# A change to a kernel

A Trainium2 kernel in raw Bass. Each change is traced through the code before it is run; then its result is given, and at the end why.

## The inputs

The reference program's inputs, by name, type and shape:

~~~text
x: float32 [3125, 256]
src: int32 [53125]
dst: int32 [53125]
edge_type_16: int32 [53125]
L0_gnn_Wf: float32 [16, 256, 256]
L0_gnn_Wb: float32 [16, 256, 256]
L0_gnn_loop_weight: float32 [256, 256]
L0_gnn_forward_bias: float32 [256]
L0_gnn_backward_bias: float32 [256]
L0_gnn_self_bias: float32 [256]
L0_mix_ln1_w: float32 [256]
L0_mix_ln1_b: float32 [256]
L0_mix_Wx: float32 [256, 256]
L0_mix_bx: float32 [256]
L0_mix_Wq: float32 [32, 32]
L0_mix_Wk: float32 [32, 32]
L0_mix_Wv: float32 [32, 32]
L0_mix_Wo: float32 [256, 256]
L0_mix_bo: float32 [256]
L0_mix_ln2_w: float32 [256]
L0_mix_ln2_b: float32 [256]
L0_mix_W1: float32 [1024, 256]
L0_mix_b1: float32 [1024]
L0_mix_W2: float32 [256, 1024]
L0_mix_b2: float32 [256]
L0_ffn_Wr: float32 [256, 8]
L0_ffn_br: float32 [8]
L0_ffn_ln_g: float32 [8, 256]
L0_ffn_ln_b: float32 [8, 256]
L0_ffn_W1: float32 [8, 256, 1024]
L0_ffn_b1: float32 [8, 1024]
L0_ffn_W2: float32 [8, 1024, 256]
L0_ffn_b2: float32 [8, 256]
~~~

## The kernel

This version passes the check below. Parts that the changes do not touch are left out, as marked.

~~~python
import concourse.bass as bass
from concourse import mybir
N, C, E, R = 3125, 256, 53125, 16
P = 128
NT = 25
NP = NT * P
EC = 416
KC, CW = 13, 32
QB, QW = 2, 16
NQ, QK, HW = EC // 8, CW // 8, 8
NG = EC // QW
GK = NT * KC
# ... lines 13 to 15 left out
NX, TOPK = 8, 2
AUX = 12 + C
TE = (P * EC + NT * (P - 1)) // P
TX = (N * TOPK + NX * (P - 1)) // P
# ... lines 20 to 28 stand in the diff
C_ROW = C_TOK + NT
C_N = C_ROW + 1
# ... lines 31 to 46 left out
def half_constants(np):
    row = np.concatenate([np.repeat(np.arange(LT), QB), np.repeat(np.arange(P), QB), np.arange(TE)])
    return np.broadcast_to(row.astype(np.float16), (P, H_N))
class Engine:
    def __init__(self, e, ns, sem):
        self.e, self.ns, self.sem, self.n = e, ns, sem, 0
    def wait(self, sem, value):
        if value > 0:
            self.e.wait_ge(sem, value)
    def link(self, ins):
        ins.then_inc(self.sem, 1)
        self.n += 1
        self.e.wait_ge(self.sem, self.n)
    def mark(self, ins):
        ins.then_inc(self.sem, 1)
        self.n += 1
    def join(self):
        self.e.wait_ge(self.sem, self.n)
    def barrier(self, sem, n, parties=4):
        self.e.drain().then_inc(sem, 1)
        self.e.wait_ge(sem, parties * n)
# ... lines 68 to 70 left out
def build(nc, a, out):
    from contextlib import ExitStack
    ctx = ExitStack()
    ds = bass.ds
# ... lines 75 to 80 left out
    with ctx:
        def sb(name, cols, dt=f32, rows=P):
            return ctx.enter_context(nc.sbuf_tensor(name, [rows, cols], dt))
        nsem = [0]
        scope = []
        def sem(name, whole=False):
            nsem[0] += 1
            s_ = nc.alloc_semaphore(f"{name}_{nsem[0]}")
            if not whole:
                scope.append(s_)
            return s_
        def sems(name, n, whole=False):
            return [sem(f"{name}{i}", whole) for i in range(n)]
        def end_of_block():
# ... lines 95 to 102 stand in the diff
        small = sb("small", 860)
        ps = [ctx.enter_context(nc.psum_tensor(f"bank{i}", [P, 512], f32)) for i in range(8)]
# ... lines 105 to 107 left out
        def ar(off, n, rows=P):
            return arena[0:rows, off:off + n]
# ... lines 110 to 121 left out
        til, base, incl, gst = (sm(NT) for _ in range(4))
# ... lines 123 to 126 left out
        brow = sb("brow", 512, bf16, 96)
        rows_o = sb("rows_o", C, bf16, 96)
        rows_2 = sb("rows_2", C, bf16, 96)
        row_sel = sb("row_sel", P, bf16, 96)
        lw = sb("lw", 512)
        kmax = sb("kmax", C)
        Pm = sb("Pm", 512)
        gmap_b = sb("gmap_bwd", TE, i32, 64)
        s_v, s_a = sem("dve", True), sem("act", True)
# ... lines 136 to 140 left out
        vec, act, pe = nc.vector, nc.scalar, nc.tensor
# ... lines 142 to 145 left out
        def tile_stats(src, t):
            V.mark(vec.bn_stats(st[:, ds(t * 6, 6)], src[:, ds(t * C, C)]))
# ... lines 148 to 170 left out
        def first_norm(a0, a1, i):
# ... lines 172 to 177 left out
            V.mark(vec.tensor_tensor(d, me, mo, ALU.subtract))
# ... lines 179 to 201 left out
        def norm_apply(dst, t, src, m, r):
            return vec.tensor_scalar(dst, src[:, ds(t * C, C)], m[:, ds(t, 1)], r[:, ds(t, 1)],
                                     ALU.subtract, ALU.mult)
        def three_parts(rows, raw, part):
            for j in range(3):
# ... lines 207 to 210 left out
                if j < 2:
                    V.link(vec.tensor_tensor(raw, raw, part, ALU.subtract))
        L0 = 0
        F0 = 1248
        ACCF, IDXF = 880, 7305
        WM0 = IDXF + 2 * TE
# ... lines 217 to 226 stand in the diff
        sorts = (so_f, so_b)
        ei = [ar(L0 + j * EC, EC).bitcast(i32) for j in range(3)]
# ... lines 229 to 231 left out
        key16, so_f.place, so_f.ltile = (ar(h + 208 * j, 208).bitcast(f16) for j in range(3))
        so_f.vAB = ar(h + 624, 416).bitcast(f16)
        h += 1040
        so_f.hcst = ar(h, H_N // 2).bitcast(f16)
        h += H_N // 2
        so_f.eqL = ar(h, LT * QW // 2).bitcast(f16)
        h += LT * QW // 2
        AB0 = h
        so_f.AB = [ar(AB0 + j * LT * QW, LT * QW).bitcast(f16) for j in range(2)]
        h += 2 * LT * QW
        tile_ge = ar(h, TE, NT)
        so_f.G16 = [ar(h + j * TE // 2, TE // 2, LT).bitcast(f16) for j in range(2)]
        h += TE
        so_f.S16 = [ar(R2 + 8192 + j * TE // 2, TE // 2, LT).bitcast(f16) for j in range(2)]
        so_f.L1C = [ar(h + 2 * LT * j, 2 * LT) for j in range(2)]
        h += 4 * LT
        so_f.FT = [ar(h + P * j, P, LT).bitcast(f16) for j in range(2)]
        h += 2 * P
        assert h <= IDXF and ACCF >= 2 * TE and ACCF + NT * (C + 1) <= IDXF, h
        assert R2 + 8192 <= 32768, R2 + 8192
        so_f.ohP = [work[:, 1024 + 1024 * j:2048 + 1024 * j].bitcast(f16) for j in range(2)]
        so_f.w, so_f.acc = QW, (1, 2)
        h = R1 + 8192
        so_b.place, so_b.ltile = (ar(h + 208 * j, 208).bitcast(f16) for j in range(2))
        so_b.vAB = ar(h + 416, 416).bitcast(f16)
        h += 832
        so_b.hcst = ar(h, H_N // 2).bitcast(f16)
        h += H_N // 2
        so_b.G16 = [ar(h + j * TE // 2, TE // 2, LT).bitcast(f16) for j in range(2)]
        h += TE
        so_b.L1C = [ar(h + 2 * LT * j, 2 * LT) for j in range(2)]
        h += 4 * LT
        assert h <= R1 + NT * EC, h
        h = SPARE
        so_b.FT = [ar(h + P * j, P, LT).bitcast(f16) for j in range(2)]
        h += 2 * P
        so_b.eqL = ar(h, LT * HW // 2).bitcast(f16)
        h += LT * HW // 2
        so_b.AB = [ar(h + j * LT * HW, LT * HW).bitcast(f16) for j in range(2)]
# ... lines 271 to 277 stand in the diff
            x.iotaL, x.iotaP, x.iotaT = half_views(x.hcst)
        hit = ar(R1, NT * EC // 2).bitcast(f16)
# ... lines 280 to 288 left out
        placei = [work[32:33, 512:512 + TE].bitcast(i32), gmap_b[32:33, :]]
        code, neg, row_f = work[:, 1024:1232].bitcast(f16), work[:, 1232:1232 + EC], work[:, 1648:1648 + EC]
        BD, BDk, BDv = (ar(AB0 + j * P, P) for j in range(3))
        WX, WOT = ar(AB0 + 384, 512), ar(AB0 + 896, 512)
        wp1, rp1, hp1 = (ar(AB0 + 1408 + j * 2 * NT, 2 * NT).rearrange("p (v t) -> p v t", v=2) for j in range(3))
# ... lines 294 to 304 stand in the diff
        s_r1f = sem("hits_done")
        s_l1i, s_l1, s_l1c, s_l1t, s_ft, s_gk, s_l2, s_post = (sem(n) for n in
            ("onehots_in", "chunk_mm", "chunk_out", "chunk_T", "chunk_T_out", "tile_onehot", "slots_mm",
             "slots_out"))
        def edge_values(d):
            key, other = (ei[1], ei[0]) if d == 0 else (ei[0], ei[1])
            V.link(vec.tensor_single_scalar(tmp_i, key, P - 1, op=ALU.bitwise_and))
            V.link(ts(so_f.vAB[:, EC:2 * EC], tmp_i, 1.0, ALU.add))
# ... lines 313 to 315 left out
            V.link(vec.tensor_copy(so_f.vAB[:, 0:EC], tmp_h))
# ... lines 317 to 324 left out
        def edge_counts(d):
# ... lines 326 to 328 left out
            V.link(vec.tensor_tensor(ct[:, 1:GK], sr[:, 1:GK], sr[:, 0:GK - 1], ALU.subtract))
            vec.tensor_tensor(sr, sr, ct, ALU.subtract).then_inc(s_cnt, 1)
# ... lines 331 to 335 left out
        def edge_places(d):
# ... lines 337 to 339 left out
            V.link(vec.tensor_tensor(off, Ss, Tt, ALU.subtract))
# ... lines 341 to 368 left out
            while n > 1:
                lo, m = (n + 1) // 2, n // 2
# ... lines 371 to 397 left out
            ts(gmapi[d], ps[3][0:1, 0:TE], float(NT - 1), ALU.min, float(W), ALU.mult).then_inc(s_gmr, 1)
# ... lines 399 to 442 left out
        SLOTS = 8 * NT
        COUNT, FIRST = [38, 118], 69
        def halves(s):
            lo, hi = ((x - FIRST) * 3 // 2 for x in (s, s + 1))
# ... lines 447 to 518 left out
        def chunk_out(d, k, bank):
# ... lines 520 to 522 left out
            act.activation(sorts[d].L1C[kk % 2], ps[bank][:, 0:2 * LT], ACT.Copy).then_inc(s_l1c, 1)
        def chunk_T_out(d, k, bank):
# ... lines 525 to 527 left out
            act.activation(sorts[d].FT[kk % 2], ps[bank][0:LT, 0:2 * P], ACT.Copy).then_inc(s_ft, 1)
# ... lines 529 to 540 left out
        zk = [work[:, 1024 + j * W:1024 + (j + 1) * W] for j in range(3)]
# ... lines 542 to 544 left out
        s_xn, s_tp, s_xT, s_pj, s_po, s_lp, s_la = (sem(n) for n in
            ("xn_ready", "transposed", "transposes_out", "proj_mm", "proj_out", "loop_mm", "loop_added"))
        s_td = sems("table_dma", 4)
        s_xk, s_xl, s_xr = sems("xT_kept", 2), sems("xT_again", 2), sems("xT_for_loop", 2)
        s_var, s_root = sem("var"), sem("root")
        def evacuate(s):
# ... lines 551 to 553 left out
            act.activation(ar(STG0 + s % 8 * 512, 512), ps[4 + s % 2][:, :], ACT.Copy).then_inc(s_po, 1)
# ... lines 555 to 562 left out
        def store_banks(d, t, h):
            s = 8 * (d * NT + t) + 2 * h + 2
            S.e.wait_ge(s_po, s)
            S.e.dma_start(tv[d][ds(t * P, P), h * 1024:(h + 1) * 1024],
# ... lines 567 to 577 left out
        def loop_xT(t):
            S.e.wait_ge(s_pj, 2 * SLOTS)
            S.wait(s_lp, t - 1)
# ... lines 581 to 593 stand in the diff
        def gather(e, m):
            d, j = divmod(m, EC)
            if GS <= j < RING:
                G.wait(s_sm, d * TE + j - GS + 1)
            elif m >= RING:
# ... lines 599 to 605 stand in the diff
            vec.tensor_tensor(oh_all[:, b:b + 4, :], iota.unsqueeze(1).broadcast_to(four),
                              loc[n // TE][:, c:c + 4].unsqueeze(2).broadcast_to(four),
                              ALU.is_equal).then_inc(s_oh, 1)
        def sum_tile(e, n):
# ... lines 610 to 612 left out
            if j < EC:
                m = d * EC + j
                e.wait_ge(s_ga[m % GS], 16 * (m // GS + 1))
            if n % 4 == 0:
                e.wait_ge(s_oh, n // 4 + 1)
            if n == WIDE:
# ... lines 619 to 626 stand in the diff
            for n in range(lo, hi):
                sum_tile(e, n)
        column, place = {}, {}
        def load_places(n):
            t = n % TE
            _, at = nc.values_load_multi_w_load_instructions(
# ... lines 633 to 638 stand in the diff
                gmapi[n // TE][0:1, t:t + 4], engines=(vec.engine,), min_val=0, max_val=(NT - 1) * W,
                skip_runtime_bounds_check_because="edge_places clamps the tile to NT - 1 before it multiplies by W")
            column.update((n + i, v) for i, v in enumerate(at))
        def add_sums(e, lo, hi):
            for n in range(lo, hi):
# ... lines 644 to 646 left out
                e.wait_ge(s_sm, n + 1)
                V.wait(s_ac, n)
                to = acc[d][:, ds(column.pop(n), W)]
                vec.tensor_tensor(to, to, ps[sum_bank(n)][:, 0:W], ALU.add).then_inc(s_ac, 1)
                if n % 4 == 1 and n + 3 < 2 * TE:
                    load_columns(n + 3)
                if n % 4 == 3 and n + OHS - 3 < 2 * TE:
# ... lines 654 to 660 stand in the diff
        latest, user = {}, []
        for n_ in range(2 * TE):
            user.append(latest.get(sum_bank(n_)))
            latest[sum_bank(n_)] = n_
        M1E, KME, M2E, MCE, M3E, M4E = (TE + n for n in (111, 123, 162, 169, 215, 220))
        def rows_upto(t):
            return TE - LEFT + 8 * t if t <= 3 else TE + (M1E - TE) * (t - 3) // (NT - 3)
# ... lines 668 to 674 left out
            return M4E + fed * min(k, paced) // paced + DRIFT * max(0, min(k - paced, 12)) // 12
        def mlp_upto(i):
# ... lines 677 to 683 stand in the diff
        qin = [ar(TMP + 1024 + C * j, C) for j in range(4)]
        qT = [ar(TMP + 2048 + C * j, C) for j in range(2)]
# ... lines 686 to 688 left out
        assert TMP + 3072 <= R1 + NT * EC - 512
        W1T_off, W2T_off = STG0, STG0 + 2048
        z2 = [Pm[:, j * C:(j + 1) * C] for j in range(2)]
        s_z, s_zt, s_zT, s_kq, s_kqc, s_kmx, s_q, s_qe, s_mrow = (sem(n) for n in
            ("z_row", "z_transposed", "zT", "kq_mm", "kq_out", "kmax", "q_minus_max", "q_exp", "kq_row"))
        s_mdma = sems("kq_dma", 3)
        s_xp, s_xv, s_xa = (sem(n) for n in ("mixer_products", "mixer_vectors", "mixer_copies"))
# ... lines 696 to 698 left out
        s_ki, s_qi = sems("k_in", 4), sems("q_in", 4)
        s_ks, s_ke, s_km = (sem(n) for n in ("k_minus_max", "k_exp", "kz_mm"))
        s_qt, s_qc, s_at, s_h = sem("q_transposed"), sem("qT"), sem("attn_mm"), sem("h_out")
        TURNS = (NT + 1) // 2
        EARLY = 22
        s_nm, s_z2, s_z2t, s_zc, s_m1, s_gl, s_m2, s_ad, s_bi, s_w1 = (sem(n) for n in
            ("minus_mean", "z2", "z2_transposed", "z2T", "mlp1", "gelu", "mlp2", "mlp_added", "bias_in",
             "mlp_weights"))
        def in_fours(eng, step, after=None, job=None):
# ... lines 708 to 716 left out
        def bin_positions(key, cols, bins, pos, sets, s_cnt, s_tot, bank):
            c_, t_, l_, b_, i_, end = (x[:, 0:bins] for x in (cnt, tot, til, base, incl, ends))
            views = []
            for g0, g1, hit, run in sets:
# ... lines 721 to 724 left out
                V.link(vec.tensor_tensor(h3, key.unsqueeze(1).broadcast_to(shape),
                                         iota[:, g0:g1].unsqueeze(2).broadcast_to(shape), ALU.is_equal))
# ... lines 727 to 729 left out
                V.link(vec.tensor_tensor(c_[:, g0 + 1:g1], end[:, g0 + 1:g1], end[:, g0:g1 - 1], ALU.subtract))
# ... lines 731 to 739 left out
            V.link(vec.tensor_tensor(b_, i_, l_, ALU.subtract))
            V.link(ts(b_, b_, float(P), ALU.mult, -1.0, ALU.add))
            V.link(vec.tensor_tensor(b_, b_, bank[:, 0:bins], ALU.add))
            for n, (g0, g1, h3, r3) in enumerate(views):
                V.link(vec.tensor_tensor(b_[:, g0 + 1:g1], b_[:, g0 + 1:g1], end[:, g0:g1 - 1], ALU.subtract))
                V.link(vec.tensor_tensor(r3, r3, b_[:, g0:g1].unsqueeze(2).broadcast_to([P, g1 - g0, cols]),
# ... lines 746 to 757 left out
        wr, br = sm(2 * NX), sm(NX)
        wgt = sm(2 * NT)
        key52, pos52, place52, tile52 = (sm(2 * NT) for _ in range(4))
# ... lines 761 to 769 left out
        s_cs = sem("router_sums")
# ... lines 771 to 781 left out
        PG = 10
        ohr = ar(8192, 2 * NT * P)
        ohq = [xn[:, j * 2 * NT * TX:(j + 1) * 2 * NT * TX].rearrange("p (t v q) -> p t v q", v=2, q=TX)
               for j in range(2)]
# ... lines 786 to 792 stand in the diff
            ("token_T", "token_T_out", "logits", "token_rows", "out_rows"))
        s_c5, s_t5, s_d, s_dw = sem("counts"), sem("totals"), sem("difference"), sem("ratio")
        s_o5, s_q5, s_m5, s_sl = (sem(n) for n in ("place_onehots", "tile_onehots", "slot_mm", "slots"))
# ... lines 796 to 802 left out
        s_w1x = sems("expert_weights", 4)
        s_g7, s_a7 = sems("token_gather", 4), sems("expert_rows", AR)
        s_t7, s_x7, s_h7, s_c7, s_y7, s_o7, s_sc = (sem(n) for n in
# ... lines 806 to 814 left out
        with nc.Block() as block:
            @block.gpsimd
            def _(e):
                G.e = e
                e.wait_ge(s_gmr, 2)
# ... lines 820 to 825 stand in the diff
                for m in range(EC):
                    gather(e, m)
# ... lines 828 to 833 left out
                for i, t in enumerate(SHARED):
                    xt = X1[:, ds(t * C, C)]
# ... lines 836 to 870 left out
            def _(e):
                S.e = e
                e.dma_start(cst[:, :], a["cst"]).then_inc(ld, 16)
                for j in range(4):
                    for c in range(2):
                        e.dma_start(ar(R2 + c * 4096 + j * 1024, 1024),
                                    a["Wf"][c * P:(c + 1) * P, j * 1024:(j + 1) * 1024]).then_inc(ldw[j], 16)
                for j, (a0, a1) in enumerate(XG[1:]):
                    e.dma_start(X1[:, a0 * C:a1 * C].rearrange("p (t c) -> p t c", c=C),
                                a["x"][a0 * P:a1 * P, :].rearrange("(t p) c -> p t c", p=P)).then_inc(ldx[1 + j], 16)
# ... lines 881 to 887 stand in the diff
                        load_xT(NT)
                    for h in range(4):
                        store_banks(0, t, h)
                    if t == 2:
# ... lines 892 to 902 stand in the diff
                    if t + 1 < NT:
                        load_xT(NT + t + 1)
                    for h in range(4):
                        store_banks(1, t, h)
                for j in range(2):
# ... lines 908 to 913 stand in the diff
                    e.dma_start(ar(W1T_off + c * HID, HID), a["mW1T"][c * P:(c + 1) * P, :]).then_inc(s_w1, 16)
                for j in range(8):
                    e.dma_start(ar(W2T_off + j * C, C), a["mW2T"][j * P:(j + 1) * P, :]).then_inc(s_w1, 16)
                for j, k in enumerate(("fwd_b", "bwd_b")):
                    e.dma_start(rb[j], a[k].broadcast_to([P, C])).then_inc(s_bi, 16)
                for t in range(NT):
# ... lines 920 to 922 left out
                    e.dma_start(mixd[ds(t * P, P), :], kq[t % 3]).then_inc(s_mdma[t % 3], 16)
                    if t == 20:
                        for x in range(4):
                            e.wait_ge(s_mdma[x % 3], 16 * (x // 3 + 1))
                            e.dma_start(kin[x], mixd[ds(x * P, P), 0:C]).then_inc(s_ki[x], 16)
                for j in range(3):
                    e.wait_ge(s_mdma[j], 16 * len(range(j, NT, 3)))
                for t in range(4, NT):
                    S.wait(s_km, t - 3)
                    e.dma_start(kin[t % 4], mixd[ds(t * P, P), 0:C]).then_inc(s_ki[t % 4], 16)
                for t in range(NT):
                    S.wait(s_qt, t - 3)
                    e.dma_start(qin[t % 4], mixd[ds(t * P, P), C:2 * C]).then_inc(s_qi[t % 4], 16)
                e.wait_ge(s_w1, 160)
                e.wait_ge(s_bi, 32)
                e.wait_ge(s_ac, 2 * TE)
# ... lines 939 to 942 left out
                def output(x0, x1):
                    e.dma_start(ar(WE2 + x0 * 2048, (x1 - x0) * 2048).rearrange("p (x f) -> p x f", f=2048),
                                w2[:, x0:x1, :]).then_inc(s_wx, 16)
# ... lines 946 to 952 left out
                for t in range(0, NT, 5):
                    e.dma_start(out[t * P:(t + 5) * P, :].rearrange("(t p) c -> p t c", p=P),
                                X1[:, t * C:(t + 5) * C].rearrange("p (t c) -> p t c", c=C)).then_inc(s_od, 16)
                e.dma_start(out[NP:NP + P, :], X1[:, 0:C]).then_inc(s_od, 16)
                e.wait_ge(s_sl, 1)
                for u in range(UNITS):
                    x = e.value_load(gxi[0:1, first(u):first(u) + 1], min_val=0, max_val=NX - 1)
# ... lines 960 to 965 left out
                    e.dma_start(aux[u % AR].rearrange("p (x c) -> p x c", x=1), rows_x[:, ds(x, 1), :]).then_inc(
                        s_a7[u % AR], 16)
                    e.dma_start(w1b[u % 4].rearrange("p (x k h) -> p x k h", x=1, k=2),
                                w1[:, ds(x, 1), :, :]).then_inc(s_w1x[u % 4], 16)
                for j in range(4):
                    e.wait_ge(s_w1x[j], 16 * len(range(j, UNITS, 4)))
# ... lines 972 to 978 stand in the diff
                for m in (BD, BDk, BDv):
                    vec.memset(m, 0.0).then_inc(zbd, 1)
                e.wait_ge(ldx[0], 16)
                for t in range(*XG[0]):
                    tile_stats(X1, t)
                first_norm(0, 5, 1)
                for t in range(*XG[0]):
                    norm_apply(xn[:, ds(t * C, C)], t, X1, mean, rp1[:, 0, :]).then_inc(s_xn, 1)
                for j in range(1, 3):
                    e.wait_ge(ldx[j], 16)
                    for t in range(*XG[j]):
                        tile_stats(X1, t)
                first_norm(5, NT, 2)
# ... lines 992 to 1002 stand in the diff
                V.mark(vec.tensor_copy(Pm[:, :], ps[6][:, :]))
# ... lines 1004 to 1009 left out
                edge_places(0)
# ... lines 1011 to 1017 left out
                edge_places(1)
                V.mark(vec.memset(kmax[:, :], -3.0e38))
                e.wait_ge(s_pj, SLOTS)
                for n in range(0, OHS, 4):
# ... lines 1022 to 1028 stand in the diff
                    if s == SORTED:
# ... lines 1030 to 1039 stand in the diff
                    e.wait_ge(s_qe, t + 1)
                    V.link(vec.tensor_reduce(rsum, qv, AX.X, ALU.add))
                    V.link(vec.reciprocal(rsum, rsum))
                    vec.tensor_tensor(qv, qv, rsum.unsqueeze(2).broadcast_to([P, HEADS, HD]),
                                      ALU.mult).then_inc(s_mrow, 1)
                for t in range(NT):
# ... lines 1046 to 1051 left out
                    vec.tensor_tensor(qv, qv, rmax.unsqueeze(2).broadcast_to([P, HEADS, HD]),
                                      ALU.subtract).then_inc(s_q, 1)
                    if t == 3:
                        e.wait_ge(s_zb, 1)
# ... lines 1056 to 1069 left out
                def k_less(t):
                    e.wait_ge(s_ki[t % 4], 16 * (t // 4 + 1))
                    vec.tensor_tensor(kin[t % 4], kin[t % 4], kmb, ALU.subtract).then_inc(s_ks, 1)
# ... lines 1073 to 1082 left out
                for c in range(2):
                    V.link(vec.reciprocal(den[:, c:c + 1], ps[4 + c][:, C:W]))
# ... lines 1085 to 1127 left out
                e.wait_ge(s_ac, TE)
                e.wait_ge(s_la, NT)
                degrees(0)
                for i in range(TURNS):
# ... lines 1132 to 1138 left out
                    vec.tensor_tensor(pair, pair, xn[:, ds(i * 2 * C, nu * C)], ALU.add).then_inc(s_ad, 1)
                e.wait_ge(s_ac, 2 * TE)
# ... lines 1141 to 1143 left out
                def token_stats():
# ... lines 1145 to 1148 left out
                    V.link(vec.tensor_tensor(td, me, mo, ALU.subtract))
# ... lines 1150 to 1155 left out
                    V.link(vec.tensor_tensor(l23, spread(mean), csum.unsqueeze(1).broadcast_to([P, NT, NX]),
# ... lines 1157 to 1165 left out
                io = iota[:, 0:NX].unsqueeze(1).broadcast_to([P, NT, NX])
                def spread(v):
                    return v.unsqueeze(2).broadcast_to([P, NT, NX])
# ... lines 1169 to 1172 left out
                def bias_rows(t):
                    xt = X1[:, ds(t * C, C)]
                    V.mark(vec.scalar_tensor_tensor(xt, rb[1], whas[:, ds(t, 1)], xt, ALU.mult, ALU.add))
                bias_rows(0)
                for t in range(NT):
                    xt = X1[:, ds(t * C, C)]
# ... lines 1179 to 1182 left out
                    vec.scalar_tensor_tensor(xt, acc[1][:, ds(t * W, C)], winv[:, ds(t, 1)], xt,
# ... lines 1184 to 1186 left out
                    if t > 0:
                        e.wait_ge(s_xs, t)
                        tile_stats(X1, t - 1)
                e.wait_ge(s_xs, NT)
# ... lines 1191 to 1197 stand in the diff
                V.link(vec.tensor_tensor(lg3, lg3, br.unsqueeze(1).broadcast_to([P, NT, NX]), ALU.add))
                def first_max(src, top, idx):
# ... lines 1200 to 1207 left out
                vec.tensor_tensor(v2, v2, v1, ALU.subtract).then_inc(s_d, 1)
                vd2 = vd.unsqueeze(1).broadcast_to([P, 2, NT])
# ... lines 1210 to 1232 left out
                V.link(vec.tensor_tensor(even, til[:, 0:NX], odd, ALU.subtract))
                V.mark(vec.tensor_tensor_scan(pe_, even, even, 0.0, ALU.add, ALU.max))
                V.link(vec.tensor_tensor_scan(od_, odd, odd, 0.0, ALU.add, ALU.max))
                V.link(vec.scalar_tensor_tensor(sq_, od_, pe_[:, NX - 1:NX], odd, ALU.add, ALU.subtract))
                V.mark(ts(even, odd, -1000.0, ALU.mult, 1000.0, ALU.add))
                V.link(vec.tensor_tensor(ce_, ends_, sq_, ALU.subtract))
                V.mark(vec.tensor_tensor(pe_, pe_, even, ALU.add))
                V.link(ts(ce_, ce_, od_[:, NX - 1:NX], ALU.subtract, 1.0, ALU.subtract))
                V.link(vec.tensor_tensor(ce_, ce_, odd, ALU.mult))
                slots_ = cst[:, C_TILE:C_TILE + TX].unsqueeze(1).broadcast_to([P, NX, TX])
                def per_expert(x):
                    return x.unsqueeze(2).broadcast_to([P, NX, TX])
# ... lines 1245 to 1257 left out
                for j, c0, c1 in PIECES:
                    hit_, tok_ = ohq[j][:, c0:c1, 1, :], ohq[j][:, c0:c1, 0, :]
                    shape = [P, c1 - c0, TX]
                    lo, hi = j * NT + c0, j * NT + c1
# ... lines 1262 to 1297 left out
            def _(e):
                A.e = e
                e.dma_start(X1[:, 0:5 * C].rearrange("p (t c) -> p t c", c=C),
                            a["x"][0:5 * P, :].rearrange("(t p) c -> p t c", p=P)).then_inc(ldx[0], 16)
                first_root(0, 5, 1)
                def fold_load(j):
                    if j < 6:
                        o, i = ((lncol[:, 0:2], a["ln1w"]), (lncol[:, 2:4], a["ln1b"]), (lncol[:, 4:6], a["ln2w"]),
                                (lncol[:, 6:8], a["ln2b"]), (b1col, a["mb1"]), (bxcol, a["bx"]))[j]
                        e.dma_start(o, i).then_inc(ldf, 16)
                    elif j < 12:
# ... lines 1309 to 1311 left out
                        e.dma_start(o, i[cs, :]).then_inc(ldf, 16)
                    elif j < 24:
                        m, k = ((BD, "WqT"), (BDk, "WkT"), (BDv, "Wv"))[j % 3]
                        o = slice((j - 12) // 3 * HD, (j - 12) // 3 * HD + HD)
                        if j == 12:
                            e.wait_ge(zbd, 3)
                        e.dma_start(m[o, o], a[k]).then_inc(ldf, 16)
# ... lines 1319 to 1325 stand in the diff
                    act.activation(xT[n % 2], ps[0][:, 0:C], ACT.Copy).then_inc(s_xT, 1)
                transposes_out(0)
                for s in range(SLOTS):
# ... lines 1329 to 1335 left out
                    if s % 8 == 4 and s // 8 + 1 < NT:
                        transposes_out(s // 8 + 1)
# ... lines 1338 to 1343 stand in the diff
                                   scale=rstd2[:, ds(t, 1)]).then_inc(s_z, 1)
                def z_out(t):
# ... lines 1346 to 1358 left out
                def zeros(t):
                    for c in range(2500 * t, min(2500 * t + 2500, NT * W), 833):
                        n = min(833, NT * W - c, 2500 * t + 2500 - c)
                        A.mark(act.activation(acc[1][:, c:c + n], cst[:, 0:n], ACT.Copy, scale=0.0))
                    if t == 2:
                        A.join()
                        e.sem_inc(s_zb, 1)
                for t in range(NT):
# ... lines 1367 to 1370 left out
                    act.activation(kq[t % 3], ps[4 + t % 2][:, :], ACT.Copy).then_inc(s_kqc, 1)
# ... lines 1372 to 1392 left out
                act.activation(M, ps[4][:, :], ACT.Copy).then_inc(s_xa, 1)
                for t in range(NT):
                    e.wait_ge(s_qt, t + 1)
                    A.wait(s_at, t - 1)
                    act.activation(qT[t % 2], ps[t % 2][:, 0:C], ACT.Copy).then_inc(s_qc, 1)
                    if t == EARLY + 1:
                        late_root(0, EARLY, 3)
                def normalise_pair(i):
# ... lines 1401 to 1403 left out
                    for u in range(width(i)):
                        t = i * 2 + u
                        act.activation(z2[u], xn[:, ds(t * C, C)], ACT.Identity, scale=rstd[:, ds(t, 1)],
                                       bias=mean[:, ds(t, 1)]).then_inc(s_z2, 1)
# ... lines 1408 to 1428 left out
                def token_T_out(t):
                    e.wait_ge(s_xt, t + 1)
                    A.wait(s_lg, t - 3)
                    act.activation(xkT[t % 4], ps[4 + t % 4][:, 0:C], ACT.Copy).then_inc(s_xc, 1)
# ... lines 1433 to 1435 left out
                for i, t in enumerate(SHARED):
# ... lines 1437 to 1445 left out
                for t in range(NT):
                    act.activation(xn[:, ds(t * C, C)], X1[:, ds(t * C, C)], ACT.Identity, scale=rp[:, 1, t:t + 1],
# ... lines 1448 to 1457 left out
                for g in range(2 * NT // PG):
# ... lines 1459 to 1461 left out
                    oh = ohr[:, g * PG * P:(g + 1) * PG * P]
                    act.activation(oh, oh, ACT.Relu, scale=-1.0, bias=ones[:, 0:1]).then_inc(s_o5, 1)
# ... lines 1464 to 1473 left out
            def _(e):
# ... lines 1475 to 1481 stand in the diff
                                pe.matmul(ps[1 + i][:, m * C + c * P:m * C + (c + 1) * P],
                                          WX[:, c * C + i * P:c * C + (i + 1) * P], bd, start=True, stop=True)
                    for m, bd in enumerate((BDk, BD)):
                        for c in range(2):
                            pe.matmul(ps[3][0:96, m * C + c * P:m * C + (c + 1) * P],
                                      bxcol[:, c:c + 1].broadcast_to([P, 96]), bd, start=True, stop=True)
# ... lines 1488 to 1500 left out
                for s in range(SLOTS):
                    if s % 8 == 0:
                        e.wait_ge(s_xT, s // 8 + 1)
                    if s < 8 and s % 2 == 0:
                        e.wait_ge(ldw[s // 2], 32)
# ... lines 1506 to 1510 left out
                    sort_counts(e, s)
# ... lines 1512 to 1521 stand in the diff
                    if c == 0:
                        e.wait_ge(s_xl[(NT + t) % 2], 16 * (t // 2 + 1))
                    project(1, SLOTS + s)
                    late_sort_mm(e, s)
                    sums(e, forward_upto(s), forward_upto(s + 1))
# ... lines 1527 to 1541 left out
                e.wait_ge(s_po, 2 * SLOTS)
# ... lines 1543 to 1659 left out
                def token_transpose(t):
                    e.wait_ge(s_xs, t + 1)
                    T.wait(s_xc, t - 3)
                    for k in range(2):
# ... lines 1664 to 1670 stand in the diff
                last.then_inc(s_cs, 1)
                e.wait_ge(s_ac, 2 * TE)
                token_transpose(0)
                for t in range(NT):
# ... lines 1675 to 1677 left out
                    for k in range(2):
                        last = pe.matmul(ps[0][:, t * NX:(t + 1) * NX], xkT[t % 4][:, k * P:(k + 1) * P],
                                         wr[:, k * NX:(k + 1) * NX], start=(k == 0), stop=(k == 1))
# ... lines 1681 to 1691 left out
                e.wait_ge(s_wx, 2 * 16)
                def x_transpose(u):
                    T.wait(s_x7, 2 * u)
                    for i, t in enumerate(tiles(u)):
# ... lines 1696 to 1710 left out
                def layer2(u):
                    x = e.value_load(gxi[0:1, first(u):first(u) + 1], min_val=0, max_val=NX - 1)
                    for i, t in enumerate(tiles(u)):
                        T.wait(s_o7, t - 1)
                        for j in range(8):
                            e.wait_ge(s_c7, 8 * u + j + 1)
                            h = hT7[u % 2][:, j * C + i * P:j * C + (i + 1) * P]
                            last = pe.matmul(ps[5 + t % 2][:, 0:C], h, arena[:, ds(x * 2048 + (WE2 + j * C), C)],
# ... lines 1719 to 1765 left out
~~~

## The check

Each version is built for the chip and then run in the instruction-level simulator with its race detector on. The run must end, and the outputs must be finite and agree with the reference within bounds. A version can fail by a data race, a semaphore race, a deadlock, NaN or inf, wrong values, a read of memory that it has not written, or a refusal by the build. The simulator fills memory that was never written with NaN and refuses most reads of bytes that still belong to an earlier tile.

## Change 1, to the kernel above

~~~diff
--- before.py
+++ after.py
@@ -20,9 +20,12 @@
 PAIRS = (-(-N * TOPK // P) - NX + 1) // 2
 UNITS = PAIRS + TX - 2 * PAIRS
 EPS = 1e-5
+ARENA, OHS = 34780, 8
+HB, XL, XT = 6, 12 * C + 244, 12
 HALF = 1563
 f32, i32, i16, bf16, f16 = (mybir.dt.float32, mybir.dt.int32, mybir.dt.int16, mybir.dt.bfloat16,
                             mybir.dt.float16)
+f32r = mybir.dt.float32r
 ALU, ACT, AX = mybir.AluOpType, mybir.ActivationFunctionType, mybir.AxisListType
 C_ID, C_IOTA, C_TRI, C_ONE, C_VALID = 0, 128, 256, 384, 512
 C_TILE, C_PID, C_TOK = C_VALID + NT, C_VALID + NT + TE, C_VALID + NT + TE + 1
@@ -95,8 +98,11 @@
             nc.clear_and_free_semaphores(list(scope))
             scope.clear()
             nc.all_engine_barrier()
-        arena = sb("arena", 36232)
+        arena = sb("arena", ARENA)
+        with nc.sbuf_tensor("x_lead", [P, XL], f32), nc.sbuf_tensor("halves", [P, HB * (2 * C + 2)], f32r) as half_t:
+            pass
         X1 = sb("X1", NT * C)
+        onehot = sb("onehot", OHS * P, f32r)
         xn = sb("xn", NT * C)
         cst = sb("cst", C_N)
         work = sb("work", 3074)
@@ -217,10 +223,10 @@
         STG0 = WM0 + 1536
         R1 = STG0 + 4096
         R2 = R1 + NT * EC
-        RING, OHS, GS = 32, 8, 16
+        RING, GS = 32, 16
         W = C + 1
         DRIFT = NT - 1
-        SPARE = R2 + RING * W + OHS * P
+        SPARE = R2 + RING * W
         class Sort:
             pass
         so_f, so_b = Sort(), Sort()
@@ -271,7 +277,7 @@
         h += 2 * LT * HW
         so_b.S16 = [ar(h + j * TE // 2, TE // 2, LT).bitcast(f16) for j in range(2)]
         h += TE
-        assert h <= SPARE + 2320 <= 36232, h
+        assert h <= SPARE + 2320 <= ARENA, h
         so_b.ohP = [work[:, 1024 + 512 * j:1536 + 512 * j].bitcast(f16) for j in range(2)]
         so_b.w, so_b.acc = HW, (2, 3)
         for x in sorts:
@@ -294,11 +300,11 @@
         raw_rows = work[0:96, 1024:2304]
         part_rows = work[0:96, 2304:2944].bitcast(bf16)
         W_off = [R2, R1]
-        ld, lde, ldf, ldh, ldr, zbd = (sem(n) for n in
-            ("ld_const", "ld_edges", "ld_fold", "ld_half", "ld_rows", "zero"))
+        ld, lde, ldf, zbd = (sem(n) for n in
+            ("ld_const", "ld_edges", "ld_fold", "zero"))
         ldx = sems("ld_x", 3)
         XG = ((0, 5), (5, 15), (15, NT))
-        ldw, s_wb = sems("forward_weights", 4), sem("backward_weights")
+        ldw, s_wb = sems("forward_weights", 4), sem("weights_in")
         folded, s_pmo = sem("folded"), sem("fold_out")
         s_cnt, s_tot, s_ge, s_gm, s_gmr = (sem(n) for n in
             ("counts", "totals", "tiles_from", "bin_of_tile", "bin_of_tile_out"))
@@ -581,13 +587,17 @@
             S.e.dma_start(xT[t % 2], xTd[t * P:(t + 1) * P, :]).then_inc(s_xr[t % 2], 16)
         msg = [ar(R2 + j * W, W) for j in range(RING)]
         msg_ones = ar(R2, RING * W).rearrange("p (j w) -> p j w", w=W)[:, :, C]
-        oh = [ar(R2 + RING * W + j * P, P) for j in range(OHS)]
+        oh = [onehot[:, j * P:(j + 1) * P] for j in range(OHS)]
+        hi = [half_t[:, j * (C + 2):(j + 1) * (C + 2)] for j in range(HB)]
+        hi_ones = half_t[:, 0:HB * (C + 2)].rearrange("p (j w) -> p j w", w=C + 2)[:, :, C:C + 2]
+        lo = [half_t[:, HB * (C + 2) + j * C:HB * (C + 2) + (j + 1) * C] for j in range(HB)]
         msg_all = ar(R2, RING * W)
         acc = [ar(ACCF, NT * W), ar(R1, NT * W)]
         NARROW, SEG = (1, 6, 7), (2, 3, 6, 7)
         s_ga = sems("gather", GS)
-        s_oh, s_sm, s_ac, s_ones, s_zf, s_zb = (sem(n) for n in
-            ("onehots", "segment_mm", "accumulated", "ones_set", "zero_forward", "zero_backward"))
+        s_oh, s_sm, s_ac, s_ones, s_zf, s_zb, s_hi, s_lo, ldx_again = (sem(n) for n in
+            ("onehots", "segment_mm", "accumulated", "ones_set", "zero_forward", "zero_backward", "high_halves",
+             "low_halves", "ld_x_again"))
         def last_step(m):
             d, j = divmod(m, EC)
             return d * TE + min(j + DRIFT, TE - 1)
@@ -599,7 +609,7 @@
                 G.wait(s_sm, last_step(m - RING) + 1)
             e.indirect_dma_start(msg[m % RING][:, 0:C], None, table[d], bass.IndirectOffsetOnAxis(
                 ap=idx[d][:, j:j + 1], axis=0)).then_inc(s_ga[m % GS], 16)
-        oh_all = ar(R2 + RING * W, OHS * P).rearrange("p (j c) -> p j c", c=P)
+        oh_all = onehot[:, :].rearrange("p (j c) -> p j c", c=P)
         four = [P, 4, P]
         def onehots(n):
             b, c = n % OHS, n % TE
@@ -619,8 +629,15 @@
                 e.wait_ge(s_post, 2)
             if user[n] is not None:
                 e.wait_ge(s_ac, user[n] + 1)
-            pe.matmul(ps[sum_bank(n)][:, 0:W], oh[n % OHS], msg_all[:, ds(place.pop(n), W)],
-                      start=True, stop=True).then_inc(s_sm, 1)
+            if n in rank:
+                i = rank[n]
+                e.wait_ge(s_lo, i + 1)
+                pe.matmul(ps[sum_bank(n)][:, 0:C + 2], oh[n % OHS], hi[i % HB], start=True, stop=False)
+                pe.matmul(ps[sum_bank(n)][:, 0:C], oh[n % OHS], lo[i % HB], start=False, stop=True).then_inc(s_sm, 1)
+                place.pop(n)
+            else:
+                pe.matmul(ps[sum_bank(n)][:, 0:W], oh[n % OHS].bitcast(f32), msg_all[:, ds(place.pop(n), W)],
+                          start=True, stop=True).then_inc(s_sm, 1)
             if n % 4 == 1 and n + 3 < 2 * TE:
                 load_places(n + 3)
         def sums(e, lo, hi):
@@ -633,6 +650,28 @@
                 placei[n // TE][0:1, t:t + 4], engines=(pe.engine,), min_val=0, max_val=(RING - 1) * W,
                 skip_runtime_bounds_check_because="edge_places takes the tile modulo RING before it multiplies by W")
             place.update((n + i, v) for i, v in enumerate(at))
+        high_at, low_at = {}, {}
+        def load_halves(eng, at, n):
+            _, v = nc.values_load_multi_w_load_instructions(
+                placei[0][0:1, n:n + 4], engines=(eng.engine,), min_val=0, max_val=(RING - 1) * W,
+                skip_runtime_bounds_check_because="edge_places takes the tile modulo RING before it multiplies by W")
+            at.update((n + i, x) for i, x in enumerate(v) if n + i in rank)
+        def high_half(e, n):
+            i = rank[n]
+            if n % 4 == 1:
+                load_halves(act, high_at, n - 1)
+            for m in range(n - 1, n + 1):
+                e.wait_ge(s_ga[m % GS], 16 * (m // GS + 1))
+            if i >= HB:
+                e.wait_ge(s_sm, split[i - HB] + 1)
+            act.activation(hi[i % HB][:, 0:C], msg_all[:, ds(high_at.pop(n), C)], ACT.Copy).then_inc(s_hi, 1)
+        def low_half(e, n):
+            i = rank[n]
+            if n % 4 == 1:
+                load_halves(vec, low_at, n - 1)
+            e.wait_ge(s_hi, i + 1)
+            vec.tensor_tensor(lo[i % HB], msg_all[:, ds(low_at.pop(n), C)], hi[i % HB][:, 0:C],
+                              ALU.subtract).then_inc(s_lo, 1)
         def load_columns(n):
             t = n % TE
             _, at = nc.values_load_multi_w_load_instructions(
@@ -654,7 +693,11 @@
                     onehots(n + OHS - 3)
         LEFT = 24
         def forward_upto(s):
-            return min(TE - LEFT, max(0, (s - 2) * (TE - LEFT) // (SLOTS - 4)))
+            return min(TE - LEFT, max(0, (s - 4) * (TE - LEFT) // (SLOTS - 6)))
+        def halves_upto(s, ahead):
+            return min(TE - LEFT, forward_upto(s + 1) + ahead) if s >= 4 else 0
+        split = [n for n in range(TE - LEFT) if n % 2 == 1]
+        rank = {n: i for i, n in enumerate(split)}
         WIDE = forward_upto(SORTED + 1)
         def sum_bank(n):
             return NARROW[n % len(NARROW)] if n < WIDE else SEG[n % len(SEG)]
@@ -677,7 +720,7 @@
             return mlp_step(16 * i)
         kq = [ar(SPARE + 512 * j, 512) for j in range(3)]
         KXT, M = ar(SPARE + 1536, C), ar(SPARE + 1792, 512)
-        assert SPARE + 2304 <= 36232
+        assert SPARE + 2304 <= ARENA
         TMP = R1 + NT * W
         rb = [ar(R1 + NT * EC - 512 + j * C, C) for j in range(2)]
         kin = [ar(TMP + C * j, C) for j in range(4)]
@@ -786,7 +829,7 @@
         rbw = [ar(TMP + j * C, C) for j in range(4)]
         SHARED = [t for t in range(NT) if t % 3]
         ROWS = ((0, 5), (5, 10), (10, 15), (15, 20), (20, NT))
-        s_w, s_wx = sem("router_in"), sem("experts_in")
+        s_wx = sem("experts_in")
         s_deg, s_bw, s_pb = (sem(n) for n in ("degrees", "bias_rows", "bias_added"))
         s_za, s_xs, s_nm2 = (sem(n) for n in ("token_norm", "token_sum", "token_stats"))
         s_xt, s_xc, s_lg, s_xo, s_od = (sem(n) for n in
@@ -820,6 +863,7 @@
                 nc.gpsimd.memset(acc[0], 0.0).then_inc(s_zf, 1)
                 e.wait_ge(s_pj, SLOTS)
                 nc.gpsimd.memset(msg_ones, 1.0).then_inc(s_ones, 1)
+                nc.gpsimd.memset(hi_ones, 1.0).then_inc(s_ones, 1)
                 e.wait_ge(s_post, 1)
                 for h in range(4):
                     e.wait_ge(s_td[h], 16 * NT)
@@ -881,7 +925,7 @@
                 e.dma_start(ei[1], a["dst"]).then_inc(lde, 16)
                 e.dma_start(ei[0], a["src"]).then_inc(lde, 16)
                 e.dma_start(ei[2], a["et"]).then_inc(lde, 16)
-                e.dma_start(so_f.hcst, a["half"]).then_inc(ldh, 16)
+                e.dma_start(so_f.hcst, a["half"]).then_inc(lde, 16)
                 for t in range(NT):
                     keep_xT(t)
                     if t == NT - 1:
@@ -892,11 +936,11 @@
                         for c in range(2):
                             e.dma_start(lw[:, c * C:(c + 1) * C], a["lw"][c * P:(c + 1) * P, :]).then_inc(s_wb, 16)
                         for c in range(2):
-                            e.dma_start(wr[:, c * NX:(c + 1) * NX], a["Wr"][c * P:(c + 1) * P, :]).then_inc(s_w, 16)
-                        e.dma_start(br, a["br"].broadcast_to([P, NX])).then_inc(s_w, 16)
+                            e.dma_start(wr[:, c * NX:(c + 1) * NX], a["Wr"][c * P:(c + 1) * P, :]).then_inc(s_wb, 16)
+                        e.dma_start(br, a["br"].broadcast_to([P, NX])).then_inc(s_wb, 16)
                     if t == 19:
                         e.wait_ge(s_r1f, 2)
-                        e.dma_start(so_b.hcst, a["half"]).then_inc(ldh, 16)
+                        e.dma_start(so_b.hcst, a["half"]).then_inc(lde, 16)
                         for c in range(2):
                             e.dma_start(ar(R1 + c * 4096, 4096), a["Wb"][c * P:(c + 1) * P, :]).then_inc(s_wb, 16)
                 for t in range(NT):
@@ -908,6 +952,9 @@
                     e.wait_ge(s_xk[j], 16 * len(range(j, NT, 2)))
                 for t in range(2):
                     loop_xT(t)
+                e.wait_ge(s_sm, split[-1] + 1)
+                e.dma_start(X1[:, XT * C:NT * C].rearrange("p (t c) -> p t c", c=C),
+                            a["x"][XT * P:NT * P, :].rearrange("(t p) c -> p t c", p=P)).then_inc(ldx_again, 16)
                 for h in range(4):
                     e.wait_ge(s_td[h], 16 * 2 * NT)
                 for c in range(2):
@@ -972,7 +1019,7 @@
                 e.wait_ge(s_wx, 2 * 16)
                 e.wait_ge(s_od, 6 * 16)
                 e.wait_ge(s_xo, 16 * len(ROWS))
-                e.wait_ge(s_w, 3 * 16)
+                e.wait_ge(s_wb, 7 * 16)
             @block.vector
             def _(e):
                 V.e = e
@@ -992,11 +1039,10 @@
                 for t in range(5, NT):
                     norm_apply(xn[:, ds(t * C, C)], t, X1, mean, rp1[:, 0, :]).then_inc(s_xn, 1)
                 second_norm()
-                e.wait_ge(lde, 48)
-                e.wait_ge(ldh, 16)
+                e.wait_ge(lde, 4 * 16)
                 edge_values(0)
                 e.wait_ge(folded, 1)
-                e.wait_ge(ldr, 3 * 16)
+                e.wait_ge(ldf, 27 * 16)
                 V.mark(vec.tensor_copy(row_sel[:, :], cst[0:96, C_ROW:C_ROW + 1].broadcast_to([96, P])))
                 for c in range(2):
                     V.mark(vec.tensor_copy(ar(WM0 + c * 768, 512), ps[1 + c][:, :]))
@@ -1022,7 +1068,7 @@
                     onehots(n)
                 e.wait_ge(s_gmr, 2)
                 e.wait_ge(s_zf, 1)
-                e.wait_ge(ldh, 32)
+                e.wait_ge(lde, 5 * 16)
                 for s in range(SLOTS):
                     for g, step in LATE_OPS.get(s, ()):
                         edge_onehots(1, g, step)
@@ -1030,10 +1076,15 @@
                         edge_slots(1)
                         for j in range(3):
                             V.link(vec.memset(zk[j][:, C:W], 1.0))
+                    for n in range(halves_upto(s - 1, 2), halves_upto(s, 2)):
+                        if n in rank:
+                            low_half(e, n)
                     add_sums(e, forward_upto(s), forward_upto(s + 1))
                 def loop_added(t):
                     x1 = X1[:, ds(t * C, C)]
                     e.wait_ge(s_lp, t + 1)
+                    if t == XT:
+                        e.wait_ge(ldx_again, 16)
                     vec.scalar_tensor_tensor(x1, ps[1][:, 0:C], 2.0, x1, ALU.mult, ALU.add).then_inc(s_la, 1)
                 def q_rest(t):
                     qv = kq[t % 3][:, C:2 * C].rearrange("p (h s) -> p h s", s=HD)
@@ -1191,7 +1242,7 @@
                 tile_stats(X1, NT - 1)
                 V.join()
                 token_stats()
-                e.wait_ge(s_w, 3 * 16)
+                e.wait_ge(s_wb, 7 * 16)
                 e.wait_ge(s_lg, NT)
                 V.link(vec.tensor_tensor(lg3, ps[0][:, 0:L].rearrange("p (t e) -> p t e", e=NX), l23, ALU.subtract))
                 V.link(vec.tensor_tensor(lg3, lg3, spread(rp[:, 0, :]), ALU.mult))
@@ -1319,7 +1370,7 @@
                     else:
                         k = ("self_b", "bo", "mb2")[j - 24]
                         e.dma_start(raw_rows[:, 512 + (j - 24) * C:512 + (j - 23) * C],
-                                    a[k].broadcast_to([96, C])).then_inc(ldr, 16)
+                                    a[k].broadcast_to([96, C])).then_inc(ldf, 16)
                 def transposes_out(n):
                     e.wait_ge(s_tp, n + 1)
                     A.wait(s_xk[n % 2], 16 * (n // 2))
@@ -1338,6 +1389,9 @@
                 for s in range(SLOTS):
                     evacuate(SLOTS + s)
                     late_sort_copies(s)
+                    for n in range(halves_upto(s - 1, 4), halves_upto(s, 4)):
+                        if n in rank:
+                            high_half(e, n)
                 def z_row(n):
                     t = n % NT
                     act.activation(zk[n % 3][:, 0:C], xn[:, ds(t * C, C)], ACT.Copy,
@@ -1475,7 +1529,7 @@
                 T.e = e
                 e.wait_ge(ld, 16)
                 def folds():
-                    e.wait_ge(ldf, 24 * 16)
+                    e.wait_ge(ldf, 27 * 16)
                     for i in range(2):
                         for m, bd in enumerate((BDk, BD)):
                             for c in range(2):
@@ -1512,10 +1566,10 @@
                     sort_mm(e, s)
                     if s % 8 == 3 and s // 8 + 1 < NT:
                         transpose_x(s // 8 + 1)
-                e.wait_ge(s_wb, 4 * 16)
+                e.wait_ge(s_wb, 7 * 16)
                 e.wait_ge(s_post, 1)
                 e.wait_ge(s_gmr, 2)
-                e.wait_ge(s_ones, 1)
+                e.wait_ge(s_ones, 2)
                 e.wait_ge(s_xT, NT)
                 for s in range(SLOTS):
                     t, c = s // 8, s % 8
@@ -1664,7 +1718,7 @@
                         last = pe.transpose(ps[4 + t % 4][:, k * P:(k + 1) * P], X1[:, t * C + k * P:t * C + (k + 1) * P],
                                             ident)
                     last.then_inc(s_xt, 1)
-                e.wait_ge(s_w, 3 * 16)
+                e.wait_ge(s_wb, 7 * 16)
                 e.wait_ge(s_ad, TURNS)
                 for k in range(2):
                     last = pe.matmul(ps[1][:, 0:NX], ones, wr[:, k * NX:(k + 1) * NX], start=(k == 0), stop=(k == 1))
~~~

### Trace

1. Diff, in order.
- Constants: `ARENA`=34780, `OHS`=8, `HB`=6, `XL`=3316, `XT`=12, `f32r`.
- Allocation: a smaller arena; a released pair `x_lead`/`halves` whose bytes go to `X1`; a new `onehot`.
- `SPARE` loses the `OHS * P` term, and three asserts use `ARENA`.
- `ldh`, `ldr`, `s_w` are merged into `lde`, `ldf`, `s_wb`.
- Views `hi`, `lo`, `hi_ones`; semaphores `s_hi`, `s_lo`, `ldx_again`.
- `sum_tile` gains a pair of f32r matmuls for odd tiles; `high_half` is on Act and `low_half` on Vector.
- `forward_upto` is shifted, and `split`, `rank`, `halves_upto` are added.
- GpSimd gets a second memset of ones; Sync gets an X1 reload; `loop_added` waits at tile 12.

2. Arena numbers. TE=(53248+3175)//128=440. WM0=7305+880=8185, STG0=9721, R1=13817, R2=24217, SPARE=24217+8224=32441. SPARE+2320=34761, at most 34780. kq, KXT and M end at SPARE+2304=34745. Arena plus `onehot` is 35804 columns against the old 36232, so total SBUF use shrinks by 1712 bytes before any padding. Later users of the arena such as `w1b` have left-out definitions.

3. Does the lower SPARE collide with the forward sort? `so_f.S16` occupies 32409..32849, and `so_b.FT` now starts at 32441. The backward transposes belong to the second projection loop. PE enters that loop after `e.wait_ge(s_post, 1)`, after its own forward slot matmuls. Act's FT copy follows a PE transpose of that loop. Vector's late operations follow its forward slots work. The reuse is ordered on the printed structure, though the bodies are left out.

4. Geometry of the overlay. 3316+6*514=3316+3084=6400=NT*C, so the halves occupy X1 columns 3316..6399. Tile 12 starts at 3072, and the reload covers 3072..6399, which includes every clobbered byte. Question: could allocation padding shift `half_t`? x_lead is 13264 bytes, a multiple of 16 but not of 32. Padding to 32 bytes would push `lo[5]` four columns into `onehot`. The raw allocator's alignment is not printed, and the Trainium skill gives element alignment as a rule, which holds. This remains a residual risk, not a finding.

5. Are X1's old contents dead when hi and lo are written? X1 feeds stats and `norm_apply`, which raises `s_xn`; PE transposes xn and reaches `s_pj` SLOTS. GpSimd waits `s_pj` SLOTS before `hi_ones`. Act's first high half is at s=4, after `evacuate(SLOTS+4)`. Vector's reads are earlier in its own stream, and its later `V.link` waits cover them. The later x values come from the reload, which waits `s_sm` 416. Each split tile's matmuls follow `s_lo`, hence the hi and lo writes; the memset is covered by PE's `s_ones` 2. `loop_added(12)` waits `ldx_again` 16; tiles 0..11 end at column 3071.

6. Merged counts.
- `lde`: dst, src, et, half make 64; the fifth is issued only after `s_r1f` 2, and its consumer waits 80.
- `s_wb`: lw 2, wr 2, br 1, Wb 2 make 7, matching 7*16 everywhere.
- `ldf`: 6+6+12+3 make 27.
The three row loads have no printed wait, so PE's larger fold wait depends only on Act reaching them; their call sites are left out. No printed cycle appears. Three semaphores go and three come.

7. First trips. forward_upto(4)=0 and forward_upto(5)=1*416//194=2. Act at s=4 goes to 6: n=1,3,5. Vector goes to 4: n=1,3. PE needs n=0,1. At n=1 `load_halves` reads places 0..3 and keeps 1 and 3; n=5 loads 4..7. At the end n=413 loads 412..415. No key is missing. placei is ready for Act because its `s_pj` wait follows PE's `s_gmr` wait; Vector waits `s_gmr` itself.

8. Gather coverage: Act waits m=n-1 and n for odd n, so cumulatively 0..n, the same as PE at tile n. The last is 415=EC-1, so no index is invalid. Can `s_ga` be confused, since gather 16 may be issued after tile 0 while Act has not yet waited on gather 0? PE's tile 0 had waited for the full 16, so gather 0 had landed before gather 16 was issued. Only gather 0 can first satisfy value 16. The Trainium skill warns about two DMAs in flight on one semaphore; these two are not both in flight.

9. Buffer reuse: rank i=6 is n=13 and waits `s_sm` split[0]+1=2, so both matmuls of tile 1 have read hi[0] and lo[0]. Vector inherits this through `s_hi` 7, and PE waits `s_lo` 7. A ring message p is overwritten by gather p+32 only after tile p+24; Act and Vector reads of that tile precede its matmul. Static one-hot slots are rewritten at n=3 for tiles 8..11, after `s_sm` 4.

10. Is there a deadlock in the tighter loop? Middle trip s=100: forward_upto(100)=96*416//194=205, forward_upto(101)=207. Act goes to n<211, last odd 209. Gather 209 needs `s_sm` 202, i.e. tile 201, from PE step 98. Reuse for 209 needs tile 197. Vector goes to n<209, last odd 207, supplied by Act at the same step. PE needs 205, already supplied by Vector step 99. Of PE's work in this step, Act's evacuation needs only project(100), before PE's sums. Vector's late operations now precede low halves, but PE's late matmul precedes sums of its step. In the last trip the bound is 416 at s=198, so split[-1]=415 completes and Sync's wait ends. No cycle appears.

11. Matmul pair: 258 columns fit one bank. The first starts and sets columns 0..257; the second adds lo to 0..255. The skill page on PSUM says a matmul without `first_mm` accumulates where bits are set, and both writes are on PE in order. Column 256 receives the count from `hi_ones`; the adder reads 257 columns. hi, lo and one-hot are all written as f32r; the plain path bitcasts the one-hot to f32, where 0 and 1 are unchanged. hi plus the residual keeps most of the precision. The strided memset initializes columns 256 and 257 of each hi before PE reads them, and GpSimd touches only SBUF.

12. Forecast: the riskiest new access is the halves overlay in X1, closed by the 416 wait, the reload from column 3072, and `ldx_again` before tile 12. Unseen fold call sites and allocator padding remain modest risks. The printed lines give no fault, so a pass is expected.

Verdict before the run: it passes the check (chance of passing: 73 in 100).

### Result

The version was refused by the build.

~~~text
AssertionError: memset: ap has dtype dt.float32r, which MEMSET cannot write (the compiler back end fails NEFF generation with NCC_IXCG864, an ISA check); memset a float32 bitcast of the access pattern instead, ap.bitcast(dt.float32), which fills it with the constant's float32 bits (a float32r matmul truncates the low 12 mantissa bits of whatever the tile holds)
  line 1818, in kernel: build(nc, a, out)
  line 859, in build: @block.gpsimd
  line 866, in _: nc.gpsimd.memset(hi_ones, 1.0).then_inc(s_ones, 1)
~~~

## Trying a fix

The message says that a memset may not write an access pattern of dtype float32r, and it names `nc.gpsimd.memset(hi_ones, 1.0)` in the GpSimd block. The change allocates `halves` as `f32r`, takes `half_t` from it and cuts `hi_ones` out of `half_t` by a rearrange and a slice, so the view keeps that dtype. The line that sets the fault off is the added memset; the older memset of `msg_ones` writes a float32 arena view. A repair can write 1.0 to the same two columns of each high half through a float32 view. A bitcast at the memset does this and leaves the matmul operands `hi`, `lo` and `oh` as f32r. The bits of 1.0 have zero low mantissa bits, so the truncation which the message describes loses nothing. No other printed memset writes `half_t` or `onehot`.

~~~diff
--- before.py
+++ after.py
@@ -864,5 +864,5 @@
                 e.wait_ge(s_pj, SLOTS)
                 nc.gpsimd.memset(msg_ones, 1.0).then_inc(s_ones, 1)
-                nc.gpsimd.memset(hi_ones, 1.0).then_inc(s_ones, 1)
+                nc.gpsimd.memset(hi_ones.bitcast(f32), 1.0).then_inc(s_ones, 1)
                 e.wait_ge(s_post, 1)
                 for h in range(4):
~~~

The memset now has the dtype that the message asks for, with the same bytes, count and semaphore. The element sizes are equal, so the strided view keeps its shape under the bitcast. The refusal came while the GpSimd block was built, so later blocks were not yet reached: the f32r writes by Act and Vector, the paired matmuls, register use by the added loads and the overlay on `X1` could still hide a second fault. Chance of passing: 62 in 100.

The patched version failed with a data race.

~~~text
RaceCondition: Single-core race (core 0)
WRITE(halves) without proper synchronization with prior op READ(onehot) which is PE instruction #985, but this WRITE is only synchronized with PE instructions through #982.
Prior Instruction I-28219 :  PE Matmult out=[dt.float32@bank7_set:[[512, 128], [1, 257]]] in=[dt.float32@arena_set:R[PE_tmp_28217][[34780, 128], [1, 257]], dt.float32@onehot_set:[[1024, 128], [1, 128]]] start_tensor_calc=True stop_tensor_calc=True tile_size=(128, 128) tile_position=(0, 0)  update:S[segment_mm_67]++1
Current Instruction I-6418 : DVE TensorTensor out=[dt.float32r@halves_set+2828:[[3084, 128], [1, 256]]] in=[dt.float32@arena_set:R[DVE_tmp_6423][[34780, 128], [1, 256]], dt.float32r@halves_set+1290:[[3084, 128], [1, 256]]] op=AluOpType.subtract  update:S[low_halves_73]++1
~~~

### A second try, on top of the first

The first cause held: the memset is accepted, and a second fault that it hid now shows. In the message the Vector subtract writes `halves_set+2828`, which is 6*258 + 5*256, so `lo[5]`, columns 2828 to 3083. The prior op is a PE matmul that reads columns 0 to 127 of `onehot`. These can share bytes only if `halves` runs past `X1`. The line `XL` = 12*C + 244 = 3316 leaves no spare column: 3316 + 3084 = 6400. It makes 13264 bytes, no multiple of 32; the likely padding to 13280 moves `halves` four columns on and its end to 6404, as step 4 feared. A repair can use a padded lead with room behind it. `XL` = 12*C gives 12288 bytes, a multiple of 4096, and stays inside the reload, which starts at column 3072.

~~~diff
--- before.py
+++ after.py
@@ -22,5 +22,5 @@
 EPS = 1e-5
 ARENA, OHS = 34780, 8
-HB, XL, XT = 6, 12 * C + 244, 12
+HB, XL, XT = 6, 12 * C, 12
 HALF = 1563
 f32, i32, i16, bf16, f16 = (mybir.dt.float32, mybir.dt.int32, mybir.dt.int16, mybir.dt.bfloat16,
~~~

The halves now take columns 3072 to 6155 of `X1`, 244 short of its end, so `lo[5]` cannot reach `onehot` under any likely padding. They start exactly at tile 12, where the reload and the `ldx_again` wait begin, so tiles 0 to 11 stay whole. No count or space total changes. What remains is a later fault that this early race hid, in the reload, the backward sums or the precision of the split products. Chance of passing: 77 in 100.

The patched version passed the check.

The run confirms that both edits together pass the check; the patched version was not run on a chip. The patch cures both faults for the check and keeps the overlay, the split products and all waits. It gives up 244 columns of lead, so the halves reach lower into tile 12, still within the reload. The exact padding stays likely: no run measured it.

## Why change 1 failed

Two rules decide the case. The first comes from the message of the first run: MEMSET cannot write a float32r operand, whatever its bytes and order. Before the change the neighbouring memset had only `msg_ones`, a view that `ar` takes of `arena`, which `sb` allocates with its default `f32`.

The second rule is that an overlay laid out by adding columns is sound only if its buffers start where the sum puts them; otherwise it needs spare room at its end. The message of the second run bears this out, since a write to the halves met a read of `onehot` that no wait ordered before it. Padding of the lead is the likely reason; the allocator's rule is not printed. Before the change the one-hots had a range of the arena, `R2 + RING * W` onward, and nothing was overlaid on `X1`, so the allocator's padding could not bring a second buffer onto them.

On a chip. The build refuses this version, so no program exists and nothing reaches a chip.

The trace in hindsight. Step 11 went wrong. It says "The strided memset initializes columns 256 and 257 of each hi before PE reads them, and GpSimd touches only SBUF." It checked memory and order but took it for granted that memset may write `f32r`. The printed allocation gave the operand's dtype, and step 1 listed "a second memset" without it. Step 12's "The printed lines give no fault" is false for that reason. Step 1 also says that three asserts use `ARENA`; the diff changes two.

Step 4 asked the right question about padding and named the buffer and the columns at risk, but left it as "a residual risk, not a finding", and step 12 called it modest. The second run showed the overlap, so step 4's "the halves occupy X1 columns 3316..6399" did not hold, and neither did its claim that the reload "includes every clobbered byte": the halves ran past `X1` into `onehot`, which the reload does not restore.

Step 10 also miscounts: 97*416 is 40352, which is exactly 194*208, so `forward_upto(101)` is 208. At s=100 Act stops below 212 (last odd 211), Vector stops below 210 (last odd 209), and PE sums 205, 206 and 207. Tile 207's low half comes from Vector in that same step, before its `add_sums`. Gather 211 needs `s_sm` 204, tile 203, which PE reaches at s=99. The step's finding of no cycle survives this recount.

To carry over. When a change gives a buffer the dtype float32r, list every instruction that writes a view of it and check that dtype for each opcode. A memset of a float32r view is refused even where the bytes, engine and ordering are all sound; a float32 bitcast, as the message puts it, cures it. When buffers are overlaid by adding up their columns, allow for the allocator's padding: round the lead, or leave room at the end.
